# A change to a kernel

A Trainium2 kernel in raw Bass. Each change is traced through the code before it is run; then its result is given, and at the end why.

## The inputs

From the reference program:

~~~python
kernel_name = 'mk_vit_tower_cls_d4_tok_img256_r4_ffa447'
~~~

The reference program's inputs, by name, type and shape:

~~~text
x: float32 [2, 64, 128, 64]
cls_tok: float32 [1, 1, 64]
L0_tok_W: float32 [64, 1152]
L0_attn_x_mix: float32 [6, 64]
L0_attn_W_r: float32 [64, 64]
L0_attn_W_k: float32 [64, 64]
L0_attn_W_v: float32 [64, 64]
L0_attn_W_o: float32 [64, 64]
L0_attn_A_w: float32 [64, 64]
L0_attn_B_w: float32 [64, 64]
L0_attn_b_w: float32 [64]
L0_attn_A_a: float32 [64, 64]
L0_attn_B_a: float32 [64, 64]
L0_attn_b_a: float32 [64]
L0_attn_A_g: float32 [64, 128]
L0_attn_B_g: float32 [128, 64]
L0_attn_k_k: float32 [64]
L0_attn_k_a: float32 [64]
L0_attn_r_k: float32 [64]
L0_attn_gn_w: float32 [64]
L0_attn_gn_b: float32 [64]
L0_ffn_attention_mask: float32 [8, 1, 1, 1024]
L0_ffn_wr: float32 [64, 1]
L0_ffn_br: float32 [1]
L0_ffn_w1: float32 [64, 256]
L0_ffn_b1: float32 [256]
L0_ffn_w2: float32 [256, 64]
L0_ffn_b2: float32 [64]
L1_attn_Wq: float32 [64, 64]
L1_attn_bq: float32 [64]
L1_attn_Wk: float32 [64, 64]
L1_attn_bk: float32 [64]
L1_attn_Wv: float32 [64, 64]
L1_attn_bv: float32 [64]
L1_ffn_ln1_w: float32 [64]
L1_ffn_ln2_w: float32 [64]
L1_ffn_wq: float32 [64, 64]
L1_ffn_wk: float32 [32, 64]
L1_ffn_wv: float32 [32, 64]
L1_ffn_wo: float32 [64, 64]
L1_ffn_router_w: float32 [8, 64]
L1_ffn_w1: float32 [8, 170, 64]
L1_ffn_w2: float32 [8, 64, 170]
L1_ffn_w3: float32 [8, 170, 64]
L2_attn_w_qkv: float32 [192, 64]
L2_attn_w_proj: float32 [64, 64]
L2_attn_qn_w: float32 [2]
L2_attn_kn_w: float32 [2]
L2_ffn_router_w: float32 [32, 64]
L2_ffn_router_b: float32 [32]
L2_ffn_W1: float32 [32, 64, 16]
L2_ffn_b1: float32 [32, 16]
L2_ffn_W2: float32 [32, 16, 64]
L2_ffn_b2: float32 [32, 64]
L3_attn_wq: float32 [512, 65]
L3_attn_wv: float32 [512, 65]
L3_attn_wk: float32 [8, 64]
L3_attn_fanout_w: float32 [64, 65]
L3_attn_a2a: int32 [255]
L3_ffn_gate_w: float32 [64, 8]
L3_ffn_gate_b: float32 [8]
L3_ffn_w1: float32 [8, 64, 256]
L3_ffn_b1: float32 [8, 256]
L3_ffn_w2: float32 [8, 256, 64]
L3_ffn_b2: float32 [8, 64]
~~~

## The kernel

This version passes the check below. Parts that the changes do not touch are left out, as marked.

~~~python
from contextlib import ExitStack
import numpy as np
import concourse.bass as bass
from concourse import mybir
ALU = mybir.AluOpType
ACT = mybir.ActivationFunctionType
F32 = mybir.dt.float32
I32 = mybir.dt.int32
BF16 = mybir.dt.bfloat16
AX = mybir.AxisListType
B = 2
D = 64
SEQ = 1025
P = 114
NT = 9
T = B * NT
PADSEQ = P * NT
COLS = B * PADSEQ
# ... lines 19 to 24 stand in the diff
PATTERN = ("DAPDADADDPDADADA", "DAPDADAPDADADPDA", "DAPDADADDPDADADA", "DAPDADAPDADADPDA")
class Chain:
    def __init__(self, eng, sem):
        self.eng, self.sem, self.n = eng, sem, 0
    def __call__(self, ins):
        self.n += 1
        ins.then_inc(self.sem, 1)
        self.eng.wait_ge(self.sem, self.n)
def constants():
    c = {}
    ident = np.eye(128, dtype=np.float32)
    c["c_ident"] = ident
    c["c_ident2"] = np.concatenate([np.eye(64), np.eye(64)]).astype(np.float32)
    dft = np.zeros((4, 18, 4, 16), np.float64)
    for slot in range(18):
        f, imag = slot % 9, slot // 9
        ang = 2 * np.pi * f * np.arange(16) / 16
        for g in range(4):
            dft[g, slot, g] = (-np.sin(ang) if imag else np.cos(ang)) / 4.0
# ... lines 44 to 61 left out
    rm = np.ones((P, 1), np.float32)
    rm[P - 1] = 0.0
    c["c_rowmask"] = rm
    fold = np.zeros((128, 240), np.float32)
    fold[np.arange(128), 112 + np.arange(128) % 16] = 1.0
    c["c_fold"] = fold
    blk = np.arange(128)
    c["c_block16"] = ((blk[:, None] // 16) == (blk[None, :] // 16)).astype(np.float32)
    inv = 1.0 / 10000.0 ** (np.arange(0, 16, 2, dtype=np.float32) / 16)
    freqs = np.outer(np.arange(PADSEQ, dtype=np.float32), inv)
    cos, sin = np.cos(freqs), np.sin(freqs)
    rope = np.stack([np.concatenate([cos, cos], 1), np.concatenate([-sin, sin], 1)], 1)
    c["c_rope"] = np.ascontiguousarray(rope.reshape(NT, P, 2, 16).transpose(1, 2, 0, 3)).astype(np.float32)
    c["c_negmask"] = np.where(t > s, np.float32(-1e30), np.float32(0))
    e = np.arange(8)
    c["c_before8"] = np.tile((e[None, :] < e[:, None]).astype(np.float32).reshape(1, 8, 8), (P, 1, 1))
    c["c_causal"] = (t >= s).astype(np.float32)
    c["c_keep"] = np.triu(np.ones((128, 128), np.float32))
# ... lines 80 to 85 stand in the diff
    c["c_half"] = np.stack([half == 0, half == 1], 1).astype(np.float32)
    win = np.zeros((128, 2, 47), np.float32)
    for i in range(2):
        win[:64, i, 15] = 1.0 + i
        win[64:, i, 31] = 1.0 + i
    c["c_window"] = win
    maxed = np.array([[PATTERN[i][r % 16] != "A" for r in range(128)] for i in range(4)])
    own = ((np.arange(128)[:, None] // 64) == half[None, :])
    c["c_own"] = -np.stack([own & maxed[i][None, :] for i in range(4)], 1).astype(np.float32)
    c["c_sign"] = np.stack([maxed.T & (half == h)[:, None] for h in range(2)], 2).astype(np.float32)
    ex = np.zeros((96, 8 * 170), np.float32)
    for k in range(24):
# ... lines 98 to 100 left out
def bc(ap, n):
    return ap.unsqueeze(1).to_broadcast([ap.shape[0], n, ap.shape[1]])
def bcl(ap, w):
    return ap.unsqueeze(2).to_broadcast([ap.shape[0], ap.shape[1], w])
class Core:
    def __init__(self, nc, A, ctx):
        self.nc, self.A, self.ctx = nc, A, ctx
        self.ps = ctx.enter_context(nc.psum_tensor("ps", [128, 8, 512], F32))
        self.h = self.sb("h", [P, T, D])
        self.ident = self.sb("ident", [128, 128])
        self.written = nc.alloc_semaphore(name="out_written")
        self.sems = []
    def sb(self, name, shape, dt=F32, ctx=None):
        return (ctx or self.ctx).enter_context(self.nc.sbuf_tensor(name, shape, dt))
    def sem(self, name):
        self.sems.append(self.nc.alloc_semaphore(name=name))
        return self.sems[-1]
# ... lines 118 to 120 left out
            def _(pool):
                self.nc.clear_and_free_semaphores(self.sems)
        self.sems = []
def row(ap, n):
    return ap.unsqueeze(0).to_broadcast([n, ap.shape[0]])
def transposes(nc, K, src, rows, cols, done, free=None):
# ... lines 127 to 133 left out
def pair_transposes(nc, K, x, done):
    for u in range(T // 2):
        ins = nc.tensor.transpose(K.ps[:, u // 3, (u % 3) * P:(u % 3 + 1) * P],
                                  x[:, 2 * u:2 * u + 2, :].rearrange("p a b -> p (a b)"), K.ident[0:P, 0:P])
        if u % 3 == 2:
            ins.then_inc(done, 1)
def layernorm_dve(nc, dve, link, x, out, tmp, st, var_ready, std_ready, eps=1e-5):
# ... lines 141 to 146 left out
    nc.vector.tensor_scalar(st[:, 1, :], st[:, 1, :], 1.0 / w, eps, ALU.mult, ALU.add).then_inc(var_ready, 1)
    dve.wait_ge(std_ready, 1)
    link(nc.vector.reciprocal(st[:, 3, :], st[:, 2, :]))
    link(nc.vector.tensor_tensor(out, out, bcl(st[:, 3, :], w), ALU.mult))
def root_act(nc, act, st, var_ready, std_ready, n=1):
    act.wait_ge(var_ready, n)
    nc.scalar.activation(st[:, 2, :], st[:, 1, :], ACT.Sqrt).then_inc(std_ready, 1)
def stage_embed(nc, K, A):
    with ExitStack() as ctx:
        sb = lambda n, s: K.sb("em_" + n, s, ctx=ctx)
        sem = lambda n: K.sem("em_" + n)
# ... lines 158 to 162 left out
        XT = sb("XT", [128, COLS])
# ... lines 164 to 166 left out
        emb_ps, emb_sb, tr_ps, edge_ok = sem("emb_ps"), sem("emb_sb"), sem("tr_ps"), sem("edge_ok")
        h_ok = sem("h_ok")
        ps = K.ps
        x = A["x"]
        with nc.Block() as block:
            @block.sync
            def _(sp):
                W = A["L0_tok_W"].rearrange("(a g) (s c) -> g s a c", g=4, c=64)
# ... lines 175 to 187 left out
            def _(act):
                for i in range(2):
                    act.wait_ge(wc_ps, i + 1)
                    nc.scalar.copy(Wc[:, :, 32 * i:32 * i + 32].rearrange("p l o -> p o l"),
                                   ps[:, 2 + i, :].rearrange("p (o l) -> p o l", l=16)).then_inc(wc_sb, 1)
                for g in range(NG):
                    act.wait_ge(tr_ps, g + 1)
                    nc.scalar.copy(K.h[:, 3 * g:3 * g + 3, :].rearrange("p a b -> p (a b)"),
                                   ps[0:P, g % 3, 0:192]).then_inc(h_ok, 1)
# ... lines 197 to 213 left out
            def _(pe):
# ... lines 215 to 227 left out
                for b in range(2):
                    pe.wait_ge(x_in[b], 32)
                    pe.wait_ge(pad_ok, b + 1)
                    for l in range(16):
                        for half in range(2):
                            rows = slice(64 * half, 64 * half + 64)
# ... lines 234 to 251 left out
        sb = lambda n, s: K.sb("rw_" + n, s, ctx=outer)
        TM = sb("TM", [P, T, 384])
        pre = dict(rows=sb("rows", [P, 5, 64]), rel=sb("rel", [P, 2, P]), sums=sb("sums", [P, 2]),
                   mask4=sb("mask4", [P, 4, P]), half=sb("half", [P, 8, 64]),
                   scaled_in=K.sem("rw_scaled_in"), chunks_in=K.sem("rw_chunks_in"))
# ... lines 257 to 268 left out
def rwkv_projections(nc, K, A, TM, pre):
    with ExitStack() as ctx:
        sb = lambda n, s: K.sb("rp_" + n, s, ctx=ctx)
        sem = lambda n: K.sem("rp_" + n)
        ps, ident = K.ps, K.ident
        x2 = sb("x2", [P, T, 128])
        tmp = sb("tmp", [P, T, 64])
        st = sb("st", [P, 4, T])
# ... lines 277 to 284 left out
        chain, var_ready, std_ready, x_ready, x_twice = (sem("chain"), sem("var"), sem("std"), sem("x"), sem("x_twice"))
        tr_ps, s_top, s_bot = sem("tr_ps"), sem("s_top"), sem("s_bottom")
# ... lines 287 to 290 left out
        with nc.Block() as block:
            @block.sync
            def _(sp):
                for half in range(2):
                    rows = slice(64 * half, 64 * half + 64)
# ... lines 296 to 310 left out
            def _(pool):
                nc.gpsimd.memset(BB[:], 0.0).then_inc(z_ok, 1)
                pool.wait_ge(z_ok, 1)
                nc.gpsimd.memset(S[64:128, :, 0:1], 0.0).then_inc(z_ok, 1)
                pool.wait_ge(z_ok, 2)
                pool.wait_ge(x_ready, 1)
                nc.gpsimd.tensor_copy(x2[:, :, 64:128], x2[:, :, 0:64]).then_inc(x_twice, 1)
# ... lines 318 to 390 left out
        sb = lambda n, s: K.sb("rs_" + n, s, ctx=ctx)
        sem = lambda n: K.sem("rs_" + n)
        ps, ident = K.ps, K.ident
        rows, rel, sums, c_in = pre["rows"], pre["rel"], pre["sums"], pre["scaled_in"]
        Bt, Kt = BK[:, :, 0], BK[:, :, 1]
        kk = sb("kk", [P, T, 64])
        tmp = sb("tmp", [P, T, 64])
# ... lines 398 to 405 left out
        st = sb("st", [P, 4, T])
        lm = sb("lm", [128, NT, 2])
        chain, achain = sem("chain"), sem("achain")
        w_bias, a_bias, gated, nsq, nroot, cum_ps = (sem("w_bias"), sem("a_bias"), sem("gated"), sem("nsq"),
                                                     sem("nroot"), sem("cum_ps"))
        e_ok, scaled, tr_ps, tr_sb, lm_ps = sem("exps"), sem("scaled"), sem("tr_ps"), sem("tr_sb"), sem("lm_ps")
# ... lines 412 to 447 left out
            def _(pool):
                pool.wait_ge(c_in, 112)
                nc.gpsimd.tensor_tensor(TM[:, :, A_], TM[:, :, A_], bc(rows[:, 1], T), ALU.add).then_inc(a_bias, 1)
                pool.wait_ge(scaled, 1)
                nc.gpsimd.tensor_copy(KK2[:, :, 1], KK).then_inc(kk_twice, 1)
# ... lines 453 to 498 left out
        sb = lambda n, s: K.sb("rc_" + n, s, ctx=ctx)
        ps, ident = K.ps, K.ident
        sem = lambda n: K.sem("rc_" + n)
        M4 = sb("M4", [P, T, 4, P])
        XF = sb("XF", [P, T, P])
        mask4, half, c_in = pre["mask4"], pre["half"], pre["chunks_in"]
# ... lines 505 to 614 left out
                def _(act):
                    for n in range(N):
                        act.wait_ge(t1_ps, n + 1)
                        if n >= GRPS:
                            act.wait_ge(dx_ps, n - GRPS + 1)
                        h = slice(0, P) if n < LAST else HIGH
                        nc.scalar.copy(flat(T1[h, n % GRPS]), ps[h, n % 4, 0:128]).then_inc(t1_sb, 1)
# ... lines 622 to 764 left out
        sb = lambda n, s: K.sb("ro_" + n, s, ctx=ctx)
        sem = lambda n: K.sem("ro_" + n)
        ps = K.ps
        tmp = sb("tmp", [P, T, 64])
        on = sb("on", [P, T, 64])
        st = sb("st", [P, 4, T])
# ... lines 771 to 774 left out
        c_in, chain, var_ready, std_ready = sem("c_in"), sem("chain"), sem("var"), sem("std")
        o_ok, tr_ps, tr_sb, y_ps = sem("o_ok"), sem("tr_ps"), sem("tr_sb"), sem("y_ps")
        with nc.Block() as block:
            @block.sync
            def _(sp):
                sp.dma_start(gn[:, 0, :], row(A["L0_attn_gn_w"], P)).then_inc(c_in, 16)
                sp.dma_start(gn[:, 1, :], row(A["L0_attn_gn_b"], P)).then_inc(c_in, 16)
                sp.wait_ge(z_ok, 1)
                for k in range(2):
                    sp.dma_start(Wo2[64 * k:64 * k + 64, 64 * k:64 * k + 64], A["L0_attn_W_o"]).then_inc(c_in, 16)
            @block.gpsimd
            def _(pool):
                nc.gpsimd.memset(Wo2[:], 0.0).then_inc(z_ok, 1)
# ... lines 788 to 803 left out
            def _(act):
                root_act(nc, act, st[:], var_ready, std_ready)
                for q in range(3):
                    act.wait_ge(tr_ps, q + 1)
                    nc.scalar.copy(OT[:, q], ps[:, q, 0:GRP]).then_inc(tr_sb, 1)
            @block.tensor
            def _(pe):
                pe.wait_ge(o_ok, 1)
                pair_transposes(nc, K, on, tr_ps)
                pe.wait_ge(c_in, 64)
                for q in range(3):
                    pe.wait_ge(tr_sb, q + 1)
                    for k in range(3):
                        ins = nc.tensor.matmul(ps[0:P, 3 + q, 128 * k:128 * k + 128], OT[:, q, k * P:(k + 1) * P],
                                               Wo2[:], start=True, stop=True)
                    ins.then_inc(y_ps, 1)
def stage_depths(nc, K, A):
# ... lines 821 to 823 left out
    PAIRS = T // 2
    with ExitStack() as ctx:
        sb = lambda n, s: K.sb("md_" + n, s, ctx=ctx)
        sem = lambda n: K.sem("md_" + n)
        ps = K.ps
        xn, tmp, st = sb("xn", [P, T, 64]), sb("tmp", [P, T, 64]), sb("st", [P, 4, T])
        wr = sb("wr", [P, 64])
        br = sb("br", [P, 1])
        before = sb("before", [P, P])
        w1, w2 = sb("w1", [128, 256]), sb("w2", [128, 2, 64])
        b1, b2 = sb("b1", [128, 2]), sb("b2", [128, 1])
# ... lines 835 to 840 left out
        XT = sb("XT", [128, PAIRS * P])
        HT = sb("HT", [128, 2, 2, PAIRS * P])
        YT = sb("YT", [128, PAIRS * P])
        c_in, chain, var_ready, std_ready = sem("c_in"), sem("chain"), sem("var"), sem("std")
        x_ok, w_ok, tr_ps, tr_sb, row_ps, row_sb = (sem("x_ok"), sem("w_ok"), sem("tr_ps"), sem("tr_sb"),
                                                    sem("row_ps"), sem("row_sb"))
# ... lines 847 to 989 left out
    H = 8
    with ExitStack() as ctx:
        sb = lambda n, s: K.sb("la_" + n, s, ctx=ctx)
        sem = lambda n: K.sem("la_" + n)
        ps = K.ps
        xn, tmp, st = sb("xn", [P, T, 64]), sb("tmp", [P, T, 64]), sb("st", [P, 4, T])
        Win = sb("Win", [64, 3, 64])
        WT = sb("WT", [65, 192])
        XT = sb("XT", [65, COLS])
        XE = sb("XE", [65, B, 128])
# ... lines 1000 to 1017 left out
        c_in, chain, var_ready, std_ready = sem("c_in"), sem("chain"), sem("var"), sem("std")
        x_ok, wt_ps, wt_sb, tr_ps, tr_sb = sem("x_ok"), sem("wt_ps"), sem("wt_sb"), sem("tr_ps"), sem("tr_sb")
# ... lines 1020 to 1025 left out
        qd_ok, qe_ok, q_ok, stored, loaded = sem("qd_ok"), sem("qe_ok"), sem("q_ok"), sem("stored"), sem("loaded")
# ... lines 1027 to 1241 left out
def rms_dve(nc, dve, link, x, out, tmp, st, wrow, var_ready, std_ready, eps=1e-6):
# ... lines 1243 to 1249 left out
def stage_gqa(nc, K, A):
    with ExitStack() as ctx:
        x2 = K.sb("gq_x", [P, T, 64], ctx=ctx)
        W = ExpertWeights(K, ctx)
        gqa_attention(nc, K, A, x2, W)
        moe_top2(nc, K, A, x2, W)
class ExpertWeights:
    NE, FF = 8, 170
    HID = NE * FF
    NCH = -(-HID // 128)
    def __init__(self, K, ctx):
        self.rows = [min(128, self.HID - 128 * c) for c in range(self.NCH)]
        HID, NCH = self.HID, self.NCH
# ... lines 1263 to 1267 left out
    def inputs(self, K, ctx):
        HID, NCH = self.HID, self.NCH
# ... lines 1270 to 1295 left out
        sb = lambda n, s, dt=F32: K.sb("ga_" + n, s, dt, ctx=ctx)
        sem = lambda n: K.sem("ga_" + n)
        ps = K.ps
        xh, tmp, st, st2 = sb("xh", [P, T, 64]), sb("tmp", [P, T, 64]), sb("st", [P, 4, T]), sb("st2", [P, 4, T])
# ... lines 1300 to 1303 left out
        XT = sb("XT", [128, 3, GRP])
# ... lines 1305 to 1310 left out
        c_in, chain, var_ready, std_ready = sem("c_in"), sem("chain"), sem("var"), sem("std")
        x_ok, wt_ps, wt_sb, tr_ps, tr_sb = sem("x_ok"), sem("wt_ps"), sem("wt_sb"), sem("tr_ps"), sem("tr_sb")
# ... lines 1313 to 1441 left out
        sb = lambda n, s, dt=F32: K.sb("gm_" + n, s, dt, ctx=ctx)
        sem = lambda n: K.sem("gm_" + n)
        ps = K.ps
# ... lines 1445 to 1450 left out
        c_in, z_ok, chain, s_ps, max_ok, aug_ok, t_ps, t_act, t_dve = (
            sem("c_in"), sem("zeros"), sem("chain"), sem("s_ps"), sem("max_ok"), sem("aug_ok"), sem("t_ps"),
            sem("t_act"), sem("t_dve"))
# ... lines 1454 to 1466 left out
            def _(sp):
                sp.dma_start(neg[:], A["c_negmask"]).then_inc(c_in, 16)
# ... lines 1469 to 1591 left out
        sb = lambda n, s, dt=F32: K.sb("gt_" + n, s, dt, ctx=ctx)
        sem = lambda n: K.sem("gt_" + n)
        ps = K.ps
# ... lines 1595 to 1601 left out
        tr_ps, tr_sb, o_ps, chain = sem("tr_ps"), sem("tr_sb"), sem("o_ps"), sem("chain")
        with nc.Block() as block:
            @block.gpsimd
            def _(pool):
                for n, (b, c, j, hp) in enumerate(units):
                    if j >= 3 * c:
                        pool.wait_ge(exp_ok, n + 1)
                        d = PT[:, n % 4, :, 0:P]
                        nc.gpsimd.affine_select(out=d, in_=d, compare_op=ALU.is_ge, fill=0.0, base=0,
                                                pattern=[[0, 2], [1, P]], channel_multiplier=-1).then_inc(mask_ok, 1)
# ... lines 1612 to 1698 left out
    NE, HID, NCH, rows = W.NE, W.HID, W.NCH, W.rows
    KW = 96
    with ExitStack() as ctx:
        sb = lambda n, s, dt=F32: K.sb("mt_" + n, s, dt, ctx=ctx)
        sem = lambda n: K.sem("mt_" + n)
        ps = K.ps
        xf, tmp, st = sb("xf", [P, T, 128]), sb("tmp", [P, T, 64]), sb("st", [P, 4, T])
# ... lines 1706 to 1711 left out
        lg, lt = sb("lg", [P, T, NE]), sb("lt", [P, T, NE])
        lp = sb("lp", [P, T, KW], BF16)
        WT = sb("WT", [KW, COLS], BF16)
        s1 = sb("s1", [P, 4, T])
# ... lines 1716 to 1732 left out
            def _(sp):
                sp.dma_start(lnw[:], row(A["L1_ffn_ln2_w"], P)).then_inc(c_in, 16)
                sp.dma_start(before8[:], A["c_before8"]).then_inc(c_in, 16)
                sp.dma_start(exf[:], A["c_expand"]).then_inc(c_in, 16)
            @block.gpsimd
            def _(pool):
                link = Chain(pool, pch)
                link(nc.gpsimd.memset(lp[:], 0.0))
                pool.wait_ge(c_in, 48)
                link(nc.gpsimd.tensor_copy(ex[:], exf[:]))
# ... lines 1743 to 1818 left out
                def out(g):
                    act.wait_ge(dn_ps, (g + 1) * NCH)
                    if g >= 2:
                        act.wait_ge(bk_ps, g - 1)
                    nc.scalar.copy(OT[:, g % 2], ps[:, 6, 0:GRP]).then_inc(dn_sb, 1)
# ... lines 1824 to 1851 left out
                def down(n):
                    g, c = n // NCH, n % NCH
                    r = rows[c]
                    pe.wait_ge(hid_ok, n + 1)
                    if c == 0 and g:
                        pe.wait_ge(dn_sb, g)
                    half = 64 * (n % 2)
                    nc.tensor.matmul(ps[half:half + 64, 6, 0:GRP], w2T[0:r, c], H[0:r, n % 4], start=(c < 2),
                                     stop=(c >= NCH - 2)).then_inc(dn_ps, 1)
# ... lines 1861 to 1928 left out
            def _(sp):
                sp.dma_start(W3[:], A["L2_attn_w_qkv"].rearrange("(a o) d -> o a d", a=3)).then_inc(c_in, 16)
                sp.dma_start(wp[:], A["L2_attn_w_proj"]).then_inc(c_in, 16)
                sp.dma_start(qkw[:, 0], row(A["L2_attn_qn_w"], 128)).then_inc(c_in, 16)
                sp.dma_start(qkw[:, 1], row(A["L2_attn_kn_w"], 128)).then_inc(c_in, 16)
            @block.gpsimd
            def _(pool):
                nc.gpsimd.memset(zero[:], 0.0).then_inc(zero_ok, 1)
                nc.gpsimd.memset(V1[:], 1.0).then_inc(ones_ok, 1)
# ... lines 1938 to 2099 left out
            def _(sp):
                sp.dma_start(keep[:], A["c_keep"]).then_inc(c_in, 16)
# ... lines 2102 to 2254 left out
def pairs_project(nc, K, A, Yt, YL, wpT):
    with ExitStack() as ctx:
# ... lines 2257 to 2262 left out
        with nc.Block() as block:
# ... lines 2264 to 2283 left out
            def _(act):
                for g in range(4):
                    act.wait_ge(yt_ps, g + 1)
                    nc.scalar.copy(YT[:, g // 2, 512 * (g % 2):512 * (g % 2) + 512], ps[0:64, g, :]).then_inc(yt_sb, 1)
            @block.vector
            def _(dve):
                nc.vector.memset(YT[:, :, SEQ:PADSEQ], 0.0).then_inc(last_sb, 1)
                dve.wait_ge(last_ps, 1)
                nc.vector.tensor_copy(YT[:, :, SEQ - 1], ps[0:64, 4, 0:2]).then_inc(last_sb, 1)
                for g in range(NG):
                    dve.wait_ge(o_ps, g + 1)
                    hh = K.h[:, 3 * g:3 * g + 3, :].rearrange("p a b -> p (a b)")
                    nc.vector.tensor_tensor(hh, ps[0:P, (5 + g) % 8, 0:192], hh, ALU.add)
def routed(nc, K, A, pre, E, FF, names, capacity):
    BIG = 1e30
    HID = E * FF
    NCH = HID // 128
    rw, rb, w1n, b1n, w2n, b2n = names
    XR = 96
    RING = 8
    with ExitStack() as ctx:
# ... lines 2305 to 2307 left out
        xo, tmp, st = sb("xo", [P, T, XR]), sb("tmp", [P, T, 64]), sb("st", [P, 4, T])
        rwT = sb("rwT", [64, E])
        rin = sb("rin", [E, 64]) if not capacity else None
        rbias = sb("rbias", [P, E])
        first = sb("first", [P, E])
        W1 = sb("W1", [XR, HID])
        W2 = sb("W2", [128, NCH, 64])
        b2 = sb("b2", [XR, 64])
        eye = sb("eye", [XR, E])
        XT = sb("XT", [XR, COLS])
        lg, key = sb("lg", [P, T, E]), sb("key", [P, T, E])
        s1 = sb("s1", [P, 4, T])
# ... lines 2320 to 2322 left out
        c_in, wz_ok, chain, var_ready, std_ready = sem("c_in"), sem("wz_ok"), sem("chain"), sem("var"), sem("std")
        x_ok, tr_ps, tr_sb, w1_ok, rw_ps, rw_sb = (sem("x_ok"), sem("tr_ps"), sem("tr_sb"), sem("w1_ok"),
                                                   sem("rw_ps"), sem("rw_sb"))
        lg_ps, one_ok, xo_ps, xo_sb, z_ok = sem("lg_ps"), sem("one_ok"), sem("xo_ps"), sem("xo_sb"), sem("zeros")
        up_ps, re_act, re_dve, dn_ps, dn_sb, bk_ps, bk_ok = (sem("up_ps"), sem("re_act"), sem("re_dve"), sem("dn_ps"),
                                                             sem("dn_sb"), sem("bk_ps"), sem("bk_ok"))
        if capacity:
            tri, onesP = sb("tri", [P, P]), sb("onesP", [P, P])
            rmask, pos = sb("rmask", [P, 1]), sb("pos", [P, T, E])
            run = sb("run", [P, T, E])
            yy, mk, cst = sb("yy", [P, 2, 192]), sb("mk", [P, 2, 192], mybir.dt.uint32), sb("cst", [P, 3, 192])
            e_ok, le_ok, oh_ok, cum_ps = sem("e_ok"), sem("le_ok"), sem("oh_ok"), sem("cum_ps")
        N = NG * NCH
        n_in = 9 if not capacity else 11
        with nc.Block() as block:
# ... lines 2338 to 2357 left out
            def _(pool):
                nc.gpsimd.memset(xo[:, :, 64:XR], 0.0).then_inc(z_ok, 1)
                pool.wait_ge(z_ok, 1)
                nc.gpsimd.memset(W1[64:XR], 0.0).then_inc(z_ok, 1)
                pool.wait_ge(z_ok, 2)
                nc.gpsimd.memset(b2[64:XR], 0.0).then_inc(z_ok, 1)
            @block.vector
            def _(dve):
# ... lines 2366 to 2411 left out
                def back(g):
                    dve.wait_ge(bk_ps, g + 1)
                    s = slice(3 * g, 3 * g + 3)
                    hh = K.h[:, s].rearrange("p a b -> p (a b)")
# ... lines 2416 to 2423 left out
                    FMAX = 3.4028234663852886e38
# ... lines 2425 to 2444 left out
            def _(act):
# ... lines 2446 to 2449 left out
                if not capacity:
                    act.wait_ge(rw_ps, 1)
                    nc.scalar.copy(rwT[:], ps[0:64, 6, 0:E]).then_inc(rw_sb, 1)
                else:
                    act.wait_ge(e_ok, 1)
                    nc.scalar.activation(lg[:], lg[:], ACT.Exp).then_inc(le_ok, 1)
                for g in range(NG):
                    act.wait_ge(xo_ps, g + 1)
                    nc.scalar.copy(XT[:, g * GRP:(g + 1) * GRP], ps[0:XR, g, 0:GRP]).then_inc(xo_sb, 1)
                def out(g):
                    act.wait_ge(dn_ps, (g + 1) * NCH)
                    act.wait_ge(bk_ok, g) if g else None
                    nc.scalar.copy(OT[:, g % 2], ps[:, 4 + g % 2, 0:GRP]).then_inc(dn_sb, 1)
                for g in range(NG):
                    for c in range(0, NCH, 2):
                        n = g * NCH + c
                        act.wait_ge(up_ps, n + 1)
                        if n >= RING:
                            act.wait_ge(dn_ps, n - RING + 1)
                        nc.scalar.activation(H[:, n % RING], ps[:, n % 4, 0:GRP], ACT.Relu).then_inc(re_act, 1)
# ... lines 2470 to 2473 left out
            def _(pe):
                pe.wait_ge(x_ok, 1)
                transposes(nc, K, lambda t: xo[:, t, 0:64], P, 64, tr_ps)
                pe.wait_ge(c_in, 16 * n_in)
                if not capacity:
                    nc.tensor.transpose(ps[0:64, 6, 0:E], rin[:], K.ident[0:E, 0:E]).then_inc(rw_ps, 1)
                    pe.wait_ge(rw_sb, 1)
                pe.wait_ge(tr_sb, NG)
# ... lines 2482 to 2485 left out
                ins.then_inc(lg_ps, 1)
# ... lines 2487 to 2489 left out
                if capacity:
                    pe.wait_ge(oh_ok, 2)
                    k2 = key[:].rearrange("p t e -> p (t e)")
                    nc.tensor.matmul(ps[0:P, 6, 0:T * E], tri[:], k2, start=True, stop=True)
                    nc.tensor.matmul(ps[0:P, 7, 0:T * E], onesP[:], k2, start=True, stop=True).then_inc(cum_ps, 1)
                pe.wait_ge(w1_ok, 1)
                pe.wait_ge(xo_sb, NG)
                def down(n):
                    g, c = n // NCH, n % NCH
                    pe.wait_ge(re_dve if n % 2 else re_act, n // 2 + 1)
                    if c == 0 and g >= 2:
                        pe.wait_ge(dn_sb, g - 1)
                    o = ps[64 * (c % 2):64 * (c % 2) + 64, 4 + g % 2, 0:GRP]
                    if c == 0:
                        nc.tensor.matmul(o, b2[64:XR], XT[64:XR, g * GRP:(g + 1) * GRP], start=True, stop=False)
                    nc.tensor.matmul(o, W2[:, c], H[:, n % RING], start=(c == 1), stop=(c >= NCH - 2)).then_inc(dn_ps, 1)
                def turn(g):
                    pe.wait_ge(dn_sb, g + 1)
# ... lines 2508 to 2513 left out
                for n in range(N + 2):
                    if n < N:
                        g, c = n // NCH, n % NCH
                        if n >= 4:
                            pe.wait_ge(re_dve if n % 2 else re_act, (n - 4) // 2 + 1)
                        nc.tensor.matmul(ps[:, n % 4, 0:GRP], W1[:, c * 128:(c + 1) * 128],
                                         XT[:, g * GRP:(g + 1) * GRP], start=True, stop=True).then_inc(up_ps, 1)
                    if n % 2 and n >= 3:
                        down(n - 3)
                        down(n - 2)
                        if (n - 2) % NCH == NCH - 1 and (n - 2) // NCH:
                            turn((n - 2) // NCH - 1)
                turn(NG - 1)
# ... lines 2527 to 2534 stand in the diff
    with ExitStack() as ctx:
        sb = lambda n, s, dt=F32: K.sb("ds_" + n, s, dt, ctx=ctx)
        xn = sb("xn", [P, T, 128])
        SelT = sb("SelT", [128, 2, PADSEQ])
        fT = sb("fT", [65, 64])
        acc = sb("acc", [128, B, 2, 64])
        with ExitStack() as inner:
            si = lambda n, s, dt=F32: K.sb("di_" + n, s, dt, ctx=inner)
            QH = si("QH", [128, 8, SELP])
            KH, NK = si("KH", [128, 8, SELP]), si("NK", [128, 8, SELP])
            VR = si("VR", [128, B, 4, 8, 65])
            KS = si("KS", [128, B, 4, 4])
# ... lines 2547 to 2549 left out
def distance_prepare(nc, K, A, xn, SelT, fT, QH, KH, NK, VR, KS):
    with ExitStack() as ctx:
# ... lines 2552 to 2569 left out
        c_in, z_ok, chain, var_ready, std_ready = sem("c_in"), sem("zeros"), sem("chain"), sem("var"), sem("std")
        x_ok, sel_ok, w_ps, w_sb, g_ps, g_sb, xd_ok = (sem("x_ok"), sem("sel_ok"), sem("w_ps"), sem("w_sb"),
                                                       sem("g_ps"), sem("g_sb"), sem("xd_ok"))
        q_ps, q_sb, v_ps, v_sb, ks_ps = sem("q_ps"), sem("q_sb"), sem("v_ps"), sem("v_sb"), sem("ks_ps")
        with nc.Block() as block:
            @block.sync
            def _(sp):
                sp.dma_start(ai[:], row(A["L3_attn_a2a"], P)).then_inc(c_in, 16)
                sp.dma_start(ci[:, 0:1], A["L3_attn_a2a"][0:128].unsqueeze(1)).then_inc(c_in, 16)
                sp.dma_start(ci[0:127, 1:2], A["L3_attn_a2a"][128:NSEL].unsqueeze(1)).then_inc(c_in, 16)
                sp.dma_start(tok[:], A["c_token"]).then_inc(c_in, 16)
                sp.dma_start(tokrow[:], row(A["c_tokenrow"], 128)).then_inc(c_in, 16)
# ... lines 2582 to 2592 left out
            def _(pool):
                nc.gpsimd.memset(XG1[64:65], 1.0).then_inc(z_ok, 1)
                pool.wait_ge(z_ok, 1)
                nc.gpsimd.memset(XG1[64:65, :, NSEL:SELP], 0.0).then_inc(z_ok, 1)
            @block.vector
            def _(dve):
# ... lines 2599 to 2601 left out
                nc.vector.tensor_copy(xn[:, :, 64:128], xn[:, :, 0:64]).then_inc(x_ok, 1)
# ... lines 2603 to 2608 left out
                for i in range(NT):
                    nc.vector.tensor_scalar(Sel[:, i], af[:], tok[:, i:i + 1], None, ALU.is_equal).then_inc(sel_ok, 1)
# ... lines 2611 to 2686 left out
def distance_attend(nc, K, A, QH, KH, NK, VR, KS, acc):
# ... lines 2688 to 2695 left out
    with ExitStack() as ctx:
# ... lines 2697 to 2704 left out
        c_in, qa_ok, red_ps, exp_ok, av_ps, av_sb, chain = (
# ... lines 2706 to 2708 left out
        with nc.Block() as block:
            @block.sync
            def _(sp):
                sp.dma_start(win[:], A["c_window"]).then_inc(c_in, 16)
                sp.dma_start(own[:], A["c_own"]).then_inc(c_in, 16)
# ... lines 2714 to 2746 left out
            def _(act):
                def exps(e):
# ... lines 2749 to 2751 left out
                    nc.scalar.activation(PP[:, e % 8], ps[:, e % 4, 0:SELP], ACT.Exp, scale=-0.125,
                                         bias=KS[:, e // 16, e % 4, e // 4 % 4:e // 4 % 4 + 1]).then_inc(exp_ok, 1)
                for n, (u, k, m) in enumerate(groups):
# ... lines 2755 to 2757 left out
                    if by[n] == "A":
                        if n >= RING:
                            act.wait_ge(red_ps, n - RING + 1)
                        for q in range(keys(k, m)):
                            s = 64 * k + 16 * q + m
                            ins = nc.scalar.activation(AD[:, n % RING, q], QA[:, u % 2], ACT.Abs,
                                                       bias=NK[:, u, s:s + 1])
# ... lines 2765 to 2828 left out
            def _(pool):
                nc.gpsimd.memset(YT[64:65], 1.0).then_inc(one_ok, 1)
# ... lines 2831 to 2850 left out
            def _(act):
                for g in range(NG):
                    act.wait_ge(s_ps, g + 1)
                    nc.scalar.activation(flat(sig, g), ps[0:P, g, 0:192], ACT.Sigmoid, scale=1.702).then_inc(sig_ok, 1)
                for g in range(NG):
                    act.wait_ge(tr_ps, g + 1)
                    nc.scalar.copy(YT[0:64, g * GRP:(g + 1) * GRP], ps[0:64, g, 0:GRP]).then_inc(tr_sb, 1)
            @block.vector
            def _(dve):
                nc.vector.tensor_tensor(K.h[:], K.h[:], xn[:, :, 0:64], ALU.add).then_inc(x_ok, 1)
                for g in range(NG):
                    dve.wait_ge(sig_ok, g + 1)
                    nc.vector.tensor_tensor(flat(y, g), ps[0:P, g, 0:192], flat(sig, g), ALU.mult).then_inc(y_ok, 1)
                dve.wait_ge(x_ok, 1)
                for g in range(NG):
                    dve.wait_ge(o_ps, g + 1)
                    nc.vector.tensor_tensor(flat(K.h, g), ps[0:P, g, 0:192], flat(K.h, g), ALU.add)
# ... lines 2868 to 2879 left out
            def _(sp):
                for b in range(B):
                    sp.dma_start(out[b, 0:8 * P, :].rearrange("(t p) d -> p t d", p=P),
                                 K.h[:, b * NT:b * NT + 8, :]).then_inc(written, 16)
                    sp.dma_start(out[b, 8 * P:SEQ, :], K.h[0:P - 1, b * NT + 8, :]).then_inc(written, 16)
                sp.wait_ge(written, 64)
# ... lines 2886 to 2900 left out
~~~

## The check

Each version is built for the chip and then run in the instruction-level simulator with its race detector on. The run must end, and the outputs must be finite and agree with the reference within bounds. A version can fail by a data race, a semaphore race, a deadlock, NaN or inf, wrong values, a read of memory that it has not written, or a refusal by the build. The simulator fills memory that was never written with NaN and refuses most reads of bytes that still belong to an earlier tile.

## Change 1, to the kernel above

~~~diff
--- before.py
+++ after.py
@@ -19,6 +19,7 @@
 GRP = 3 * P
 NG = T // 3
 LAST = P - 2
+SLOTS = 336
 DECAY = -0.6065306597126334
 MID = 56
 LEVELS = (2, 4, 8, 16, 32)
@@ -80,6 +81,9 @@
     for n in (8, 32):
         c[f"c_eye{n}"] = np.eye(n, dtype=np.float32)
         c[f"c_first{n}"] = np.tile(np.arange(n, 0, -1, dtype=np.float32)[None, :], (P, 1))
+    slot = np.arange(8, dtype=np.float32) * SLOTS - 1
+    c["c_slot"] = np.tile(slot[None, :], (P, 1)).astype(np.float32)
+    c["c_dump"] = (8 * SLOTS + np.arange(T, dtype=np.float32)[None, :] * P + np.arange(P)[:, None]).astype(np.float32)
     c["c_token"] = np.ascontiguousarray(np.arange(PADSEQ, dtype=np.float32).reshape(NT, P).T)
     c["c_tokenrow"] = np.arange(PADSEQ, dtype=np.float32)
     half = (np.arange(128) // 16) % 2
@@ -2527,8 +2531,249 @@
 def stage_switch(nc, K, A):
     routed(nc, K, A, "sw_", 32, 16, ["L2_ffn_" + n for n in ("router_w", "router_b", "W1", "b1", "W2", "b2")], None)
 def stage_capacity(nc, K, A):
-    slots = -(-5 * B * SEQ // (4 * 8))
-    routed(nc, K, A, "cp_", 8, 256, ["L3_ffn_" + n for n in ("gate_w", "gate_b", "w1", "b1", "w2", "b2")], slots)
+    E, FF, HALF, PARTS_ = 8, 256, 4, 3
+    CAP = -(-5 * B * SEQ // (4 * 8))
+    TILE = SLOTS // PARTS_
+    ROWS = E * SLOTS + T * P
+    with ExitStack() as ctx:
+        sb = lambda n, s, dt=F32: K.sb("cp_" + n, s, dt, ctx=ctx)
+        sem = lambda n: K.sem("cp_" + n)
+        ps = K.ps
+        xbuf = nc.dram_tensor("cp_xbuf", [ROWS, 64], F32, kind="Internal").ap()
+        ybuf = nc.dram_tensor("cp_ybuf", [ROWS, 64], F32, kind="Internal").ap()
+        xo, tmp, st = sb("xo", [P, T, 64]), sb("tmp", [P, T, 64]), sb("st", [P, 4, T])
+        gate, rbias, first = sb("gate", [128, E]), sb("rbias", [P, E]), sb("first", [P, E])
+        tri, onesP, rmask = sb("tri", [P, P]), sb("onesP", [P, P]), sb("rmask", [P, 1])
+        slot, dump = sb("slot", [P, E]), sb("dump", [P, T])
+        W1, W2 = sb("W1", [128, HALF, FF]), sb("W2", [128, 2 * E, 64])
+        b1in, b2in = sb("b1in", [2 * E, 128]), sb("b2in", [HALF, 128])
+        bT = sb("bT", [128, 2 * E + HALF])
+        zero = sb("zero", [128, 24 * 64])
+        XT = sb("XT", [128, T // 2 * P])
+        lg, key, pos, run = sb("lg", [P, T, E]), sb("key", [P, T, E]), sb("pos", [P, T, E]), sb("run", [P, T, E])
+        s1 = sb("s1", [P, 8, T])
+        idx = sb("idx", [P, T], mybir.dt.uint32)
+        XS = sb("XS", [TILE, HALF, PARTS_, 2, 64])
+        XE = sb("XE", [128, HALF, SLOTS])
+        H = sb("H", [128, 2 * HALF, 2, SLOTS])
+        OE = sb("OE", [128, HALF, SLOTS])
+        YS = sb("YS", [TILE, HALF, PARTS_, 2, 64])
+        YG = sb("YG", [P, T, 64])
+        mk, cst = sb("mk", [P, 2, 192], mybir.dt.uint32), sb("cst", [P, 3, 192])
+        c_in, zero_ok, zeroed, chain, var_ready, std_ready = (sem("c_in"), sem("zero"), sem("zeroed"), sem("chain"),
+                                                              sem("var"), sem("std"))
+        x_ok, b_ps, b_sb, tr_ps, tr_sb, lg_ps, e_ok, le_ok, oh_ok, cum_ps = (
+            sem("x_ok"), sem("b_ps"), sem("b_sb"), sem("tr_ps"), sem("tr_sb"), sem("lg_ps"), sem("e_ok"), sem("le_ok"),
+            sem("oh_ok"), sem("cum_ps"))
+        idx_ok, sent, slots_in, xe_ps, xe_sb = (sem("idx_ok"), sem("sent"), sem("slots_in"),
+                                                         sem("xe_ps"), sem("xe_sb"))
+        back_in = [sem(f"back{g}") for g in range(NG)]
+        up_ps, re_act, re_dve, dn_ps, dn_sb, ys_ps, ys_sb, stored = (
+            sem("up_ps"), sem("re_act"), sem("re_dve"), sem("dn_ps"), sem("dn_sb"), sem("ys_ps"), sem("ys_sb"),
+            sem("stored"))
+        rows = lambda buf, h, e: buf[(HALF * h + e) * SLOTS:(HALF * h + e + 1) * SLOTS].rearrange("(i p) d -> p i d",
+                                                                                               p=TILE)
+        with nc.Block() as block:
+            @block.sync
+            def _(sp):
+                for h in range(2):
+                    sp.dma_start(gate[64 * h:64 * h + 64], A["L3_ffn_gate_w"]).then_inc(c_in, 16)
+                sp.dma_start(rbias[:], row(A["L3_ffn_gate_b"], P)).then_inc(c_in, 16)
+                sp.dma_start(first[:], A["c_first8"]).then_inc(c_in, 16)
+                sp.dma_start(tri[:], A["c_causal"]).then_inc(c_in, 16)
+                sp.dma_start(rmask[:], A["c_rowmask"]).then_inc(c_in, 16)
+                sp.dma_start(slot[:], A["c_slot"]).then_inc(c_in, 16)
+                sp.dma_start(dump[:], A["c_dump"]).then_inc(c_in, 16)
+                sp.dma_start(b1in[:], A["L3_ffn_b1"].rearrange("e (j p) -> (e j) p", j=2)).then_inc(c_in, 16)
+                for h in range(2):
+                    sp.dma_start(b2in[:, 64 * h:64 * h + 64], A["L3_ffn_b2"][HALF * h:HALF * h + HALF]
+                                 ).then_inc(c_in, 16)
+                sp.wait_ge(zero_ok, 1)
+                sp.dma_start(xbuf[0:E * SLOTS].rearrange("(p k) d -> p (k d)", p=128),
+                             zero[:, 0:E * SLOTS // 128 * 64]).then_inc(zeroed, 16)
+                sp.dma_start(ybuf[E * SLOTS:ROWS].rearrange("(p k) d -> p (k d)", p=P),
+                             zero[0:P, 0:T * 64]).then_inc(zeroed, 16)
+                for h in range(2):
+                    sp.dma_start(W1[64 * h:64 * h + 64],
+                                 A["L3_ffn_w1"][HALF * h:HALF * h + HALF].rearrange("e d f -> d e f")).then_inc(c_in, 16)
+                sp.dma_start(W2[:], A["L3_ffn_w2"].rearrange("e f d -> (e f) d").rearrange("(c p) d -> p c d", p=128)
+                             ).then_inc(c_in, 16)
+                sp.wait_ge(sent, 16 * T)
+                for e in range(HALF):
+                    for h in range(2):
+                        sp.dma_start(XS[:, e, :, h, :], rows(xbuf, h, e)).then_inc(slots_in, 16)
+                for e in range(HALF):
+                    sp.wait_ge(ys_sb, e + 1)
+                    for h in range(2):
+                        sp.dma_start(rows(ybuf, h, e), YS[:, e, :, h, :]).then_inc(stored, 16)
+            @block.gpsimd
+            def _(pool):
+                nc.gpsimd.memset(zero[:], 0.0).then_inc(zero_ok, 1)
+                pool.wait_ge(zeroed, 32)
+                pool.wait_ge(idx_ok, 1)
+                for t in range(T):
+                    nc.gpsimd.indirect_dma_start(xbuf[:, :], bass.IndirectOffsetOnAxis(ap=idx[:, t:t + 1], axis=0),
+                                                 xo[:, t, :], None, bounds_check=ROWS - 1, oob_is_err=False
+                                                 ).then_inc(sent, 16)
+                pool.wait_ge(stored, 16 * 2 * HALF)
+                for t in range(T):
+                    nc.gpsimd.indirect_dma_start(YG[:, t, :], None, ybuf[:, :],
+                                                 bass.IndirectOffsetOnAxis(ap=idx[:, t:t + 1], axis=0),
+                                                 bounds_check=ROWS - 1, oob_is_err=False).then_inc(back_in[t // 3], 16)
+            @block.vector
+            def _(dve):
+                link = Chain(dve, chain)
+                tt = nc.vector.tensor_tensor
+                link(nc.vector.memset(onesP[:], 1.0))
+                for k, v in enumerate((1e4, -1e4, 0.0)):
+                    link(nc.vector.memset(cst[:, k], v))
+                layernorm_dve(nc, dve, link, K.h[:], xo[:], tmp[:], st[:], var_ready, std_ready)
+                nc.vector.tensor_copy(st[:, 0, :], st[:, 3, :]).then_inc(x_ok, 1)
+                dve.wait_ge(c_in, 16 * 14)
+                logits = ps[0:P, 6:8, 0:T // 2 * E].rearrange("p i (u e) -> p i u e", e=E)
+                dve.wait_ge(lg_ps, 1)
+                link(tt(lg[:].rearrange("p (u i) e -> p i u e", i=2), logits,
+                        rbias[:].unsqueeze(1).unsqueeze(1).to_broadcast([P, 2, T // 2, E]), ALU.add))
+                link(nc.vector.tensor_reduce(s1[:, 0], lg[:], AX.X, ALU.max))
+                tt(lg[:], lg[:], bcl(s1[:, 0], E), ALU.subtract).then_inc(e_ok, 1)
+                dve.wait_ge(le_ok, 1)
+                link(nc.vector.tensor_reduce(s1[:, 1], lg[:], AX.X, ALU.add))
+                link(nc.vector.reciprocal(s1[:, 1], s1[:, 1]))
+                link(tt(lg[:], lg[:], bcl(s1[:, 1], E), ALU.mult))
+                link(nc.vector.tensor_reduce(s1[:, 0], lg[:], AX.X, ALU.max))
+                link(tt(key[:], lg[:], bcl(s1[:, 0], E), ALU.is_equal))
+                link(tt(key[:], key[:], bc(first[:], T), ALU.mult))
+                link(nc.vector.tensor_reduce(s1[:, 1], key[:], AX.X, ALU.max))
+                link(tt(key[:], key[:], bcl(s1[:, 1], E), ALU.is_equal))
+                for b in range(B):
+                    t = b * NT + NT - 1
+                    nc.vector.tensor_scalar(key[:, t], key[:, t], rmask[:, 0:1], None, ALU.mult).then_inc(oh_ok, 1)
+                dve.wait_ge(oh_ok, 2)
+                link(tt(pos[:], key[:], bc(slot[:], T), ALU.mult))
+                link(nc.vector.tensor_reduce(s1[:, 4], pos[:], AX.X, ALU.add))
+                link(tt(s1[:, 4], s1[:, 4], dump[:], ALU.subtract))
+                dve.wait_ge(cum_ps, 1)
+                link(nc.vector.memset(run[:, 0], 0.0))
+                for t in range(1, T):
+                    link(tt(run[:, t], ps[0:P, 7, E * (t - 1):E * t], run[:, t - 1], ALU.add))
+                link(tt(pos[:], ps[0:P, 6, 0:T * E].rearrange("p (t e) -> p t e", e=E), run[:], ALU.add))
+                link(tt(pos[:], pos[:], key[:], ALU.mult))
+                link(nc.vector.tensor_reduce(s1[:, 2], pos[:], AX.X, ALU.add))
+                link(nc.vector.tensor_scalar(s1[:, 3], s1[:, 2], 0.5, None, ALU.is_gt))
+                link(nc.vector.scalar_tensor_tensor(s1[:, 3], s1[:, 2], float(CAP), s1[:, 3], ALU.is_le, ALU.mult))
+                link(tt(s1[:, 4], s1[:, 4], s1[:, 2], ALU.add))
+                link(tt(s1[:, 4], s1[:, 4], s1[:, 3], ALU.mult))
+                link(tt(s1[:, 4], s1[:, 4], dump[:], ALU.add))
+                nc.vector.tensor_copy(idx[:], s1[:, 4]).then_inc(idx_ok, 1)
+                link(tt(s1[:, 3], s1[:, 3], s1[:, 0], ALU.mult))
+                for e in range(1, HALF, 2):
+                    dve.wait_ge(xe_ps, e + 1)
+                    nc.vector.tensor_copy(XE[:, e], ps[:, e, 0:SLOTS]).then_inc(xe_sb, 1)
+                for u in range(2 * HALF):
+                    e, j = HALF + u // 2, u % 2
+                    dve.wait_ge(up_ps, u + 1)
+                    nc.vector.tensor_scalar(H[:, u, 1], ps[:, 5 + 2 * (u % 2), 0:SLOTS], bT[:, 2 * e + j:2 * e + j + 1],
+                                            0.0, ALU.add, ALU.max).then_inc(re_dve, 1)
+                for e in range(HALF):
+                    dve.wait_ge(ys_ps, e + 1)
+                    nc.vector.tensor_copy(YS[:, e].rearrange("p i h d -> p (i h d)"), ps[0:TILE, 4 + e, 0:384]
+                                          ).then_inc(ys_sb, 1)
+                FMAX = 3.4028234663852886e38
+                for g in range(NG):
+                    s = slice(3 * g, 3 * g + 3)
+                    dve.wait_ge(back_in[g], 16 * 3)
+                    hh = K.h[:, s].rearrange("p a b -> p (a b)")
+                    y = YG[:, s].rearrange("p a b -> p (a b)")
+                    link(tt(YG[:, s], YG[:, s], bcl(s1[:, 3, s], 64), ALU.mult))
+                    for k, (op, v) in enumerate(((ALU.is_gt, FMAX), (ALU.is_lt, -FMAX), (ALU.not_equal, None))):
+                        if v is None:
+                            link(tt(mk[:, g % 2], y, y, op))
+                        else:
+                            link(nc.vector.tensor_scalar(mk[:, g % 2], y, v, None, op))
+                        link(nc.vector.copy_predicated(y, mk[:, g % 2], cst[:, k]))
+                    link(tt(hh, y, hh, ALU.add))
+            @block.scalar
+            def _(act):
+                def out(e):
+                    act.wait_ge(dn_ps, e + 1)
+                    nc.scalar.activation(OE[:, e], ps[:, e, 0:SLOTS], ACT.Identity,
+                                         bias=bT[:, 2 * E + e:2 * E + e + 1]).then_inc(dn_sb, 1)
+                root_act(nc, act, st[:], var_ready, std_ready)
+                act.wait_ge(b_ps, 1)
+                nc.scalar.copy(bT[:], ps[:, 3, 0:2 * E + HALF]).then_inc(b_sb, 1)
+                for g in range(3):
+                    act.wait_ge(tr_ps, g + 1)
+                    nc.scalar.copy(XT[:, g * GRP:(g + 1) * GRP], ps[:, g, 0:GRP]).then_inc(tr_sb, 1)
+                act.wait_ge(e_ok, 1)
+                nc.scalar.activation(lg[:], lg[:], ACT.Exp).then_inc(le_ok, 1)
+                for e in range(0, HALF, 2):
+                    act.wait_ge(xe_ps, e + 1)
+                    nc.scalar.copy(XE[:, e], ps[:, e, 0:SLOTS]).then_inc(xe_sb, 1)
+                for u in range(2 * HALF):
+                    e, j = u // 2, u % 2
+                    act.wait_ge(up_ps, u + 1)
+                    nc.scalar.activation(H[:, u, 0], ps[:, 4 + 2 * (u % 2), 0:SLOTS], ACT.Relu,
+                                         bias=bT[:, 2 * e + j:2 * e + j + 1]).then_inc(re_act, 1)
+                    if j and e:
+                        out(e - 1)
+                out(HALF - 1)
+            @block.tensor
+            def _(pe):
+                pe.wait_ge(c_in, 16 * 14)
+                nc.tensor.transpose(ps[:, 3, 0:2 * E], b1in[:], K.ident[0:2 * E, 0:2 * E])
+                nc.tensor.transpose(ps[:, 3, 2 * E:2 * E + HALF], b2in[:], K.ident[0:HALF, 0:HALF]).then_inc(b_ps, 1)
+                pe.wait_ge(x_ok, 1)
+                pair_transposes(nc, K, xo, tr_ps)
+                for t in range(T):
+                    r = slice(64 * (t % 2), 64 * (t % 2) + 64)
+                    pe.wait_ge(tr_sb, t // 6 + 1)
+                    ins = nc.tensor.matmul(ps[0:P, 6 + t % 2, t // 2 * E:(t // 2 + 1) * E],
+                                           XT[r, t // 2 * P:(t // 2 + 1) * P], gate[r], start=True, stop=True)
+                ins.then_inc(lg_ps, 1)
+                pe.wait_ge(oh_ok, 2)
+                k2 = key[:].rearrange("p t e -> p (t e)")
+                nc.tensor.matmul(ps[0:P, 6, 0:T * E], tri[:], k2, start=True, stop=True)
+                nc.tensor.matmul(ps[0:P, 7, 0:T * E], onesP[:], k2, start=True, stop=True).then_inc(cum_ps, 1)
+                pe.wait_ge(idx_ok, 1)
+                pe.wait_ge(b_sb, 1)
+                for e in range(HALF):
+                    pe.wait_ge(slots_in, 16 * 2 * HALF)
+                    for i in range(PARTS_):
+                        ins = nc.tensor.transpose(ps[:, e, i * TILE:(i + 1) * TILE],
+                                                  XS[:, e, i].rearrange("p h d -> p (h d)"), K.ident[0:TILE, 0:TILE])
+                    ins.then_inc(xe_ps, 1)
+                def up(u):
+                    e, j = u // 2, u % 2
+                    if j == 0:
+                        pe.wait_ge(xe_sb, HALF)
+                    if u >= 2:
+                        pe.wait_ge(re_act, u - 1)
+                        pe.wait_ge(re_dve, u - 1)
+                    for h in range(2):
+                        r = slice(64 * h, 64 * h + 64)
+                        ins = nc.tensor.matmul(ps[:, 4 + 2 * (u % 2) + h, 0:SLOTS], W1[r, e, j * 128:j * 128 + 128],
+                                               XE[r, e], start=True, stop=True)
+                    ins.then_inc(up_ps, 1)
+                def down(e):
+                    pe.wait_ge(re_act, 2 * e + 2)
+                    pe.wait_ge(re_dve, 2 * e + 2)
+                    for j in range(2):
+                        for h in range(2):
+                            ins = nc.tensor.matmul(ps[64 * h:64 * h + 64, e, 0:SLOTS],
+                                                   W2[:, 2 * (HALF * h + e) + j], H[:, 2 * e + j, h], start=j == 0,
+                                                   stop=j == 1, skip_group_check=True)
+                    ins.then_inc(dn_ps, 1)
+                for u in range(2 * HALF):
+                    up(u)
+                    if u % 2 and u > 1:
+                        down(u // 2 - 1)
+                down(HALF - 1)
+                for e in range(HALF):
+                    pe.wait_ge(dn_sb, e + 1)
+                    for i in range(PARTS_):
+                        ins = nc.tensor.transpose(ps[0:TILE, 4 + e, 128 * i:128 * i + 128],
+                                                  OE[:, e, i * TILE:(i + 1) * TILE], K.ident[:])
+                    ins.then_inc(ys_ps, 1)
 NSEL = 255
 SELP = 256
 def stage_distance(nc, K, A):
~~~

### Trace

**Step 1. The hunks in order.**
- Hunk 1 adds `SLOTS = 336`.
- Hunk 2 adds `c_slot` [P, 8] and `c_dump` [P, 18].
- Hunk 3 replaces the capacity call to `routed` with a dispatch stage. It has two Internal DRAM buffers of `ROWS` × 64, about thirty SBUF tensors, all eight PSUM banks and 35 semaphores. It scatters rows to expert slots, runs the experts in pairs (e, e+4) and gathers the rows back.

**Step 2. Constants and rows.** P = 114, T = 18, so ROWS = 2688 + 2052 = 4740. `c_dump` broadcasts [1,18] with [114,1] to [114,18]; its largest value is 2688 + 1938 + 113 = 4739, inside `bounds_check=ROWS - 1`. CAP = ceil(10250/32) = 321, no more than 336. TILE = 112, and 3·112 = 336.

**Step 3. Does the input count match?** `c_in` receives gate 2, rbias 1, first 1, tri 1, rmask 1, slot 1, dump 1, b1in 1, b2in 2, W1 2, W2 1, which is 14. Both waits ask for 16·14, the complete total, so no partial DMA count can satisfy them.

**Step 4. Clearing DRAM.** 2688 rows over 128 partitions give 21 rows each, 1344 floats of the 1536 in `zero`. 2052 rows over 114 give 18 each, 1152 floats. SP waits `zero_ok`; Pool waits `zeroed` 32 before the first scatter. Expert rows of `xbuf` and dump rows of `ybuf` therefore have landed. Expert rows of `ybuf` are left to the eight stores, and dump rows of `xbuf` are never read.

**Step 5. Layernorm and transposes.** `x_ok` sits on a copy of `st`, not on the write of `xo`. Can PE read `xo` early? `layernorm_dve` ends with `link(...tensor_tensor(out...))`, and the link waits for that write before the copy issues. The pair transposes fill banks 0 to 2 and signal `tr_ps` three times; ACT copies 342 columns each into XT, 1026 wide. The biases go to bank 3, columns 0:16 and 16:20, as [128,16] and [128,4]. A later transpose clears flag bits there, not data.

**Step 6. Router matmuls.** t=0 uses rows 0:64 into bank 6, columns 0:8. t=1 uses rows 64:128 into bank 7. t=17 goes to bank 7, columns 64:72. The Trainium skill's PSUM page names different row tiles writing one bank as a collision. Here the row tile and the bank both follow t%2, so they never meet. `tr_sb` is awaited at t//6+1, which covers pair t//2. The increment on t=17 suffices because matmuls finish in program order.

**Step 7. Router arithmetic.** The logits view is [P,2,9,8], matched by lg with t = 2u+i and the broadcast rbias. There are three free dimensions and only one PSUM input. ACT's exp lies between `e_ok` and `le_ok`. Multiplying by 8..1 and comparing with the maximum leaves one choice per row. The two row-mask writes raise `oh_ok` to 2, which both DVE and PE await. PE then overwrites banks 6 and 7; the logits read was linked long before.

**Step 8. Is the slot index right?** For expert 3 and position 1 the slot sum is 1007. The formula gives (1007 − dump + 1)·1 + dump = 1008 = 3·336. At position 321 it gives 1328, below 1344. At position 322 the kept flag is 0 and the index is dump. A masked row has position 0, fails `is_gt` 0.5 and also goes to dump. `run` adds the totals of earlier tiles for t = 1, 9, 17 alike; position is then inclusive cumulative plus run. All values are integers below 2^24, exact on conversion to uint32. Destinations are unique within and across the scatters, so repeated-index loss does not arise.

**Step 9. Scatter to XS.** Pool waits `idx_ok`; `idx` and `xo` stay unchanged afterwards. Eighteen scatters raise `sent` to 288, and SP waits for exactly 288. The eight loads raise `slots_in` to 128, and PE waits for all 128 even at e=0. A race detector treating the dynamic destination as the whole of `xbuf` could object to unordered scatters; the actual rows are disjoint, and the Trainium skill does not say how a detector treats them.

**Step 10. XE.** For e=0..3 the outputs are [128,112] at columns 0, 112 and 224 of bank e. Banks 0 to 2 were read before `tr_sb` reached 3, and bank 3 before `b_sb`. ACT takes e=0,2 and DVE e=1,3; PE waits `xe_sb` for all four, so which engine comes first does not matter.

**Step 11. Up matmuls.** u=0 writes banks 4 and 5, u=1 banks 6 and 7, u=2 banks 4 and 5 again. Row tile h=0 always has an even bank and h=1 an odd one. u=2 waits `re_act` 1 and `re_dve` 1, and u=7 waits 6 of each, which is completion of u=5, the former user. ACT reads the even bank and DVE the odd. Bias columns 2e+j match `(e j)` order. bT reaches DVE through b_sb, PE and up_ps. H has eight distinct u slots, so nothing is reused.

**Step 12. Down matmuls: do the accumulation groups clear one another?** The order is j0h0, j0h1, j1h0, j1h1 in bank e. The skill's PSUM page makes the zero region bank × written quadrants. h=0 covers quadrants 0 and 1, h=1 covers 2 and 3, so each start clears only its own bits. Different column tiles may share a bank. XE's reads of those banks ended before up(0).

**Step 13. Can ACT and PE block each other?** PE issues up(3), down(0), up(4), up(5), down(1). ACT finishes u=3 and then waits dn_ps 1. down(0) needs only counts of 2, already given. up(4) needs 3 and up(5) needs 4, both incremented before ACT's wait. The last turn, up(7), down(2), down(3), follows the same pattern. No cycle forms.

**Step 14. Return path.** Final transposes use banks 4 to 7 after down(3), which awaited 8 increments on each side. Each gives [112,128] at 128i, and 384 columns map to (i h d). Stores follow `ys_sb`, and Pool awaits `stored` 128. Each `back_in[g]` gets three gathers and is awaited at 48, the full count, with no other group's gather on it.

**Step 15. Last arithmetic and space.** `s1[:,3]` is multiplied by the maximum probability after the index is made. Dropped rows fetch zero and are weighted zero. Every mask and predicated copy is linked. The new stage is 21,527 floats per partition, about 84 KiB; with `h` and `ident` the total is far below 208 KiB. Original lines for weight and layernorm are left out, so exact equivalence to them cannot be confirmed there.

**Step 16. Weighing.** No fault emerges. The riskiest access is the gather from `ybuf`, closed by `pool.wait_ge(stored, 16 * 2 * HALF)` together with the zeroed wait. What remains is the treatment of the indirect scatters by the race detector, plus the unseen lines. The forecast is a pass.

Verdict before the run: it passes the check (chance of passing: 80 in 100).

### Result

The version passed the check. It also gave the right result on a Trainium2 chip.

## Why change 1 passed

A near version failed with a semaphore race:

~~~text
SemaphoreRace: DVE (I-17142) waits for semaphore $177 cp_back_in >= 48, which can be met by Pool (I-16945) (incremented it to 16), Pool (I-16948) (incremented it to 32), Pool (I-16951) (incremented it to 48) and also by Pool (I-16987) (incremented it to 240), Pool (I-16990) (incremented it to 256), Pool (I-16993) (incremented it to 272): on hardware the wait may pass after either.
~~~

From that version to this one:

~~~diff
--- before.py
+++ after.py
@@ -2566,6 +2566,7 @@
             sem("x_ok"), sem("b_ps"), sem("b_sb"), sem("tr_ps"), sem("tr_sb"), sem("lg_ps"), sem("e_ok"), sem("le_ok"),
             sem("oh_ok"), sem("cum_ps"))
-        idx_ok, sent, back_in, slots_in, xe_ps, xe_sb = (sem("idx_ok"), sem("sent"), sem("back_in"), sem("slots_in"),
+        idx_ok, sent, slots_in, xe_ps, xe_sb = (sem("idx_ok"), sem("sent"), sem("slots_in"),
                                                          sem("xe_ps"), sem("xe_sb"))
+        back_in = [sem(f"back{g}") for g in range(NG)]
         up_ps, re_act, re_dve, dn_ps, dn_sb, ys_ps, ys_sb, stored = (
             sem("up_ps"), sem("re_act"), sem("re_dve"), sem("dn_ps"), sem("dn_sb"), sem("ys_ps"), sem("ys_sb"),
@@ -2619,5 +2620,5 @@
                     nc.gpsimd.indirect_dma_start(YG[:, t, :], None, ybuf[:, :],
                                                  bass.IndirectOffsetOnAxis(ap=idx[:, t:t + 1], axis=0),
-                                                 bounds_check=ROWS - 1, oob_is_err=False).then_inc(back_in, 16)
+                                                 bounds_check=ROWS - 1, oob_is_err=False).then_inc(back_in[t // 3], 16)
             @block.vector
             def _(dve):
@@ -2681,8 +2682,5 @@
                 for g in range(NG):
                     s = slice(3 * g, 3 * g + 3)
-                    if g == NG - 1:
-                        dve.wait_ge(back_in, 16 * T)
-                    else:
-                        dve.wait_ge(back_in, 16 * (3 * g + 3))
+                    dve.wait_ge(back_in[g], 16 * 3)
                     hh = K.h[:, s].rearrange("p a b -> p (a b)")
                     y = YG[:, s].rearrange("p a b -> p (a b)")
~~~

The easiest place to break is the return path. Pool issues eighteen gathers into `YG`, no wait stands between them, and DVE starts on group g while later gathers are in flight. The near version counted all of them on one `back_in`.

Its run shows the fault. The wait for 48 can be met by the increments to 16, 32 and 48, or by ones labelled 240, 256 and 272, the fifteenth to seventeenth on that semaphore. The rule comes from the message, and the DMA page agrees: sixteen engines each post +1 independently, so when DMAs in flight share a semaphore, later ones can fill an earlier count. DVE could then multiply `YG[:, s]` before its rows had landed.

Here `.then_inc(back_in[t // 3], 16)` gives each of the six groups its own semaphore. `dve.wait_ge(back_in[g], 16 * 3)` asks for that semaphore's whole total, so only gathers 3g, 3g+1 and 3g+2 can meet it, and all three must be complete.

The other DMA waits in the stage also ask for full totals: `c_in` 224, `zeroed` 32, `sent` 288, `slots_in` 128, `stored` 128. The PSUM banks are kept apart by row tile parity in the router and up matmuls. Inside each down bank, the two accumulation groups lie in different quadrants.

The trace in hindsight. The forecast was right. Step 14 decided it: "Each `back_in[g]` gets three gathers and is awaited at 48, the full count, with no other group's gather on it" is exactly what separates this version from the near one. Step 16 nevertheless named the `ybuf` gather, closed by `stored`, as the riskiest access rather than the count that DVE awaits. The result settles the doubt of step 9: the detector accepted the eighteen unordered scatters into `xbuf`. It also settles the left-out layernorm and reference lines that step 15 could not compare, as far as the check's bounds go. The chip run was right as well; the near version on a chip is not run.

To carry over. When a consumer starts on part of a batch of DMAs still in flight, and nothing orders the later ones after its wait or after the ones that the wait counts, check that each partial wait has its own semaphore and asks for everything that semaphore will receive, since a running count on a shared one can be filled by later DMAs.
